# A change to a kernel

A Trainium2 kernel in raw Bass. Each change is traced through the code before it is run; then its result is given, and at the end why.

## The inputs

From the reference program:

~~~python
kernel_name = 'mk_seq_postln_d1_jaxref_r4_79ec0b'
_drawn_inputs = setup_inputs
def setup_inputs(seed: int=0):
    np.random.seed(seed)
    _w = jnp.asarray
    def _L0_attn_setup():
        import jax, jax.numpy as jnp
        import numpy as np
        H = 16
        DK = 128
        DV = 128
        M = 64
        EPS = 1e-05
        CLAMP = 32.0
        ROPE_BASE = 10000.0
        def _rope(x, cos, sin):
            x1, x2 = jnp.split(x, 2, axis=-1)
            return jnp.concatenate([x1 * cos - x2 * sin, x2 * cos + x1 * sin], axis=-1)
        key = jax.random.key(seed)
        ks = jax.random.split(key, 9)
        B, T, D = (1, 512, 512)
        sc = 0.02
        return {'hidden_states': jax.random.normal(ks[0], (B, T, D), jnp.float32), 'Wq': jax.random.normal(ks[1], (H * DK, D), jnp.float32) * sc, 'Wk': jax.random.normal(ks[2], (H * DK, D), jnp.float32) * sc, 'Wv': jax.random.normal(ks[3], (H * DV, D), jnp.float32) * sc, 'Wg': jax.random.normal(ks[4], (H * DV, D), jnp.float32) * sc, 'Wo': jax.random.normal(ks[5], (D, H * DV), jnp.float32) * sc, 'Ws1': jax.random.normal(ks[6], (16, D), jnp.float32) * sc, 'Ws2': jax.random.normal(ks[7], (H * M, 16), jnp.float32) * sc, 'bs2': jnp.zeros((H * M,), jnp.float32), 'g_norm_weight': jnp.ones((DV,), jnp.float32)}
    _L0_attn_in = _L0_attn_setup()
    def _L0_ffn_setup():
        import jax, jax.numpy as jnp
        import numpy as np
        key = jax.random.key(seed)
        k1, k2, k3, k4 = jax.random.split(key, 4)
        B, S, D_IN, D_OUT = (4, 1024, 512, 512)
        x = jax.random.normal(k1, (B, S, D_IN), dtype=jnp.float32)
        weight = jax.random.normal(k2, (D_OUT, D_IN), dtype=jnp.float32) * 0.02
        scale_weight = jax.random.uniform(k3, (D_OUT,), dtype=jnp.float32, minval=0.5, maxval=1.5)
        bias = jax.random.normal(k4, (D_OUT,), dtype=jnp.float32) * 0.02
        return {'x': x, 'weight': weight, 'scale_weight': scale_weight, 'bias': bias}
    _L0_ffn_in = _L0_ffn_setup()
    _d = {'L0_attn_hidden_states': _L0_attn_in['hidden_states'], 'L0_attn_Wq': _L0_attn_in['Wq'], 'L0_attn_Wk': _L0_attn_in['Wk'], 'L0_attn_Wv': _L0_attn_in['Wv'], 'L0_attn_Wg': _L0_attn_in['Wg'], 'L0_attn_Wo': _L0_attn_in['Wo'], 'L0_attn_Ws1': _L0_attn_in['Ws1'], 'L0_attn_Ws2': _L0_attn_in['Ws2'], 'L0_attn_bs2': _L0_attn_in['bs2'], 'L0_attn_g_norm_weight': _L0_attn_in['g_norm_weight'], 'L0_ffn_weight': _L0_ffn_in['weight'], 'L0_ffn_scale_weight': _L0_ffn_in['scale_weight'], 'L0_ffn_bias': _L0_ffn_in['bias']}
    _x0 = _d['L0_attn_hidden_states']
    _d['L0_attn_hidden_states'] = jax.random.normal(jax.random.fold_in(jax.random.key(seed), 1), (4, 512, 512), dtype=_x0.dtype)
    del _x0
    return _d
def setup_inputs(seed=0):
    import zlib
    import numpy as np
    out = dict(_drawn_inputs(seed))
    spreads = {'L0_attn_bs2': (0.0, 0.8), 'L0_attn_g_norm_weight': (1.0, 0.2)}
    factors = {'L0_attn_Wq': 8.0,
     'L0_attn_Wk': 8.0,
     'L0_attn_Ws1': 8.0,
     'L0_attn_Ws2': 8.0,
     'L0_ffn_bias': 3.39}
    for name, (base, spread) in spreads.items():
        noise = np.random.default_rng([zlib.crc32(name.encode()), seed]).standard_normal(out[name].shape)
        drawn = base * np.exp(spread * noise) if base else spread * noise
        out[name] = jnp.asarray(drawn.astype(out[name].dtype))
    for name, factor in factors.items():
        out[name] = (out[name] * factor).astype(out[name].dtype)
    return out
~~~

## The kernel

This version passes the check below. Parts that the changes do not touch are left out, as marked.

~~~python
from contextlib import ExitStack
import concourse.bass as bass
from concourse import mybir
P = 128
BATCH, T, D = 4, 512, 512
HEADS, DK, DV, M = 16, 128, 128, 64
RANK = 16
HG = 4
GROUPS = HEADS // HG
CB = T // P
CHUNKS = BATCH * CB
STEPS = GROUPS * CHUNKS
KT = D // P
F = HG * DK
H = HG * M
CLAMP, EPS = 32.0, 1e-5
SCALE = DK ** -0.5
WQ, WK, WV, WG, WO = range(5)
# ... lines 19 to 30 left out
def gated_slot_attention_block(nc, hs_cols, hs_rows, w_groups, ws1, small_in, ffn_w, ffn_scale, ffn_bias, out):
    with ExitStack() as ctx:
        def sb(name, cols, dt=F32):
# ... lines 34 to 36 left out
        def sem(name):
            return ctx.enter_context(nc.semaphore(name))
        x_dram = nc.dram_tensor("x_scratch", (1 + CHUNKS + STEPS, P, D), F32, kind="Internal").ap()
        w_hi = [sb(f"w_hi{m}", KT * F, F32R) for m in range(4)]
        w_lo = [sb(f"w_lo{m}", KT * F, F32R) for m in range(4)]
        wo_hi, wo_lo = sb("wo_hi", HG * D, F32R), sb("wo_lo", HG * D, F32R)
        w_raw = [sb(f"w_raw{s}", KT * F) for s in range(2)]
# ... lines 44 to 54 left out
        masked, o_sq, kT = [sb(n, F)[:, :] for n in ("masked", "o_sq", "kT")]
        gate = [sb(f"gate{s}", F)[:, :] for s in range(2)]
        kv = [sb(f"kv{s}", 2 * F)[:, :] for s in range(2)]
        prob, okT, s_clip = [sb(n, H)[:, :] for n in ("prob", "okT", "s_clip")]
        es = [sb(f"es{s}", H)[:, :] for s in range(2)]
        hs_raw = [sb(f"hs_raw{s}", KT * P) for s in range(2)]
        hs_hi = [sb(f"hs_hi{s}", KT * 2 * P, F32R) for s in range(2)]
        hs_lo = [sb(f"hs_lo{s}", KT * 2 * P, F32R) for s in range(2)]
        qT = [sb(f"qT{s}", HG * 2 * P) for s in range(2)]
# ... lines 64 to 69 left out
        pT, states, s1 = sb("pT", H), sb("states", 2 * H), sb("s1", H)
        o_gated = sb("o_gated", F)
        oT = sb("oT", 2 * F, F32R)
        oT_hi, oT_lo = oT[:, 0:F], oT[:, F:2 * F]
        ws2_low = oT
        part = [sb(f"part{s}", D) for s in range(2)]
        bank_qv, bank_kg, bank_t, bank_a, bank_c, bank_e = [
# ... lines 77 to 87 left out
        def o_of(h):
            start = 512 * (h % 2) + H + P * (h // 2)
            return bank_wo[:, start:start + P]
        def okT_of(h):
            rows, at = slice(64 * (h % 2), 64 * (h % 2) + 64), H + P * (h // 2)
            return bank_wo[rows, at:at + P]
# ... lines 94 to 101 left out
        x_row, x1, x1T_hi, x1T_lo = [quarters(t) for t in (w_raw[1], w_raw[0], w_hi[2], w_lo[2])]
        x1_bias, y_row, z = [[t[:, :] for t in four] for four in (
            (qT[0][:, 0:D], kv[0][:, 0:D], kv[1][:, 0:D], qT[0][:, D:2 * D]), (kT, kv[0][:, D:2 * D], kv[1][:, D:2 * D], o_sq), (gate[0], gate[1], masked, rope_a))]
        banks_T, banks_ffn = (bank_c, bank_e, bank_a, bank_s), (bank_qv, bank_kg, bank_t, bank_o)
        FIRST, SECOND = 0, 1
        STATS, MEAN_VAR, VAR_EPS, NEG_MEAN, RSTD, SHIFT, ROWS = range(7)
        norms = []
        for name in ("first", "second"):
            four = [sb(f"{name}_norm{s}", 12) for s in range(LAST)]
# ... lines 111 to 117 stand in the diff
        w_in = [sem(f"w_in{s}") for s in range(2)]
        halves_set, ones_set, ws2_made = sem("halves_set"), sem("ones_set"), sem("ws2_made")
        u_mm, u_hi_made, u_made = sem("u_mm"), sem("u_hi_made"), sem("u_made")
        ws1_hi_made, ws1_lo_made = sem("ws1_hi_made"), sem("ws1_lo_made")
        hs_hi_made, hs_lo_made = sem("hs_hi_made"), sem("hs_lo_made")
        w_hi_made, w_lo_made, wk_lo_made, wo_hi_made, wo_lo_made = [
            sem(n) for n in ("w_hi_made", "w_lo_made", "wk_lo_made", "wo_hi_made", "wo_lo_made")]
        q_mm, k_mm, v_mm, g_mm, s_mm, out_mm = [sem(n) for n in ("q_mm", "k_mm", "v_mm", "g_mm", "s_mm", "out_mm")]
        a_mm, okT_mm, w2_mm, o_mm, states_mm, esT_mm = [
            sem(n) for n in ("a_mm", "okT_mm", "w2_mm", "o_mm", "states_mm", "esT_mm")]
        kT_mm, pT_mm, ok_mm, oT_mm, s1_mm = [sem(n) for n in ("kT_mm", "pT_mm", "ok_mm", "oT_mm", "s1_mm")]
        s1_made, k_states_made = sem("s1_made"), sem("k_states_made")
        q_turned, q_summed, k_turned, k_summed = [sem(n) for n in ("q_turned", "q_summed", "k_turned", "k_summed")]
        kT_made, v_made, states_made, a_masked, w2_masked = [
            sem(n) for n in ("kT_made", "v_made", "states_made", "a_masked", "w2_masked")]
        th_made, gate_made, s_clipped, es_made, esT_made, cumsT_made = [
            sem(n) for n in ("th_made", "gate_made", "s_clipped", "es_made", "esT_made", "cumsT_made")]
        ok_scaled, ok_maxed, ok_shifted, prob_made, prob_summed, pT_made = [
            sem(n) for n in ("ok_scaled", "ok_maxed", "ok_shifted", "prob_made", "prob_summed", "pT_made")]
        o_squared, sq_summed, eps_scaled, var_made, rms_made, o_gated_made, o_norm_made = [
            sem(n) for n in ("o_squared", "sq_summed", "eps_scaled", "var_made", "rms_made", "o_gated_made",
                             "o_norm_made")]
        oT_hi_made, oT_lo_made, part_made = sem("oT_hi_made"), sem("oT_lo_made"), sem("part_made")
        bias_in, wf_scaled_made, wf_hi_made, wf_lo_made = [
            sem(n) for n in ("bias_in", "wf_scaled_made", "wf_hi_made", "wf_lo_made")]
        x_in = [sem(f"x_in{s}") for s in range(LAST)]
        z_out = [sem(f"z_out{s}") for s in range(LAST)]
        norm_sems = [[sem(f"{name}_{what}_made") for what in
                      ("stats", "mean_var", "var_eps", "neg_mean", "rstd", "shift", "rows")]
                     for name in ("first", "second")]
        biased_made, x1T_mm, x1T_hi_made, x1T_lo_made, ffn_mm, y_made = [
            sem(n) for n in ("biased_made", "x1T_mm", "x1T_hi_made", "x1T_lo_made", "ffn_mm", "y_made")]
# ... lines 150 to 156 left out
        def all_steps_in_line(body):
            for u in range(GROUPS * BATCH):
                g, b = divmod(u, BATCH)
                last = b == BATCH - 1
                changes = last and g < GROUPS - 1
                for c in range(CB):
                    body(u, g, b, c, changes, CB if changes or not last else CB - 1 - c)
        SLOT = {WQ: 1, WK: 0, WV: 1, WG: 0, WO: 0}
        def wo_in(g, b):
# ... lines 166 to 173 stand in the diff
        def in_pair(pair, j):
            buffer, e = pair_of(j)
            return pair[buffer][:, :].rearrange("p (k e t) -> p k e t", e=2, t=P)[:, :, e, :]
        def tiles_of(ap):
            return ap.rearrange("p (k t) -> p k t", t=P)
        def ws1_of(which):
            return ws1_split[:, :].rearrange("p (k e x) -> p k e x", e=2, x=64)[:, :, which, :]
        def ws1_tiles():
            return ws1_raw[:, :].rearrange("p (k x) -> p k x", x=64)
# ... lines 183 to 189 stand in the diff
            return ap.rearrange("p (h x) -> p h x", h=n)
        def over_heads(ap, n=HG):
            return ap.unsqueeze(1).broadcast_to([P, n, ap.shape[1]])
        def over_columns(ap, n):
            return ap.unsqueeze(2).broadcast_to([P, ap.shape[1], n])
        def last_phase(eng, lag_max, tick, begin=LAST, before=LAST, after={}):
            for t in range(begin, before):
# ... lines 197 to 206 left out
        def kv_of(slot, which):
            return kv[slot].rearrange("p (h e x) -> p h e x", e=2, x=P)[:, :, which, :]
# ... lines 209 to 212 left out
        def _(sp):
            def load_hs(slot, chunk):
                sp.dma_start(hs_raw[slot][:, :], hs_cols[chunk]).then_inc(hs_in[slot], 16)
            def load_x(slot, row):
                sp.dma_start(part[slot][:, :], row).then_inc(part_in[slot], 16)
            def load_w(m, g):
                sp.dma_start(w_raw[SLOT[m]][:, :], w_groups[g, m]).then_inc(w_in[SLOT[m]], 16)
            def w_split(hi, lo):
# ... lines 221 to 249 stand in the diff
                sp.wait_ge(norm_sems[FIRST][ROWS], j + (1 - LAST))
            def step(u, g, b, c, last, left):
                if left == CB - 1:
                    sp.dma_start(w_raw[1][:, :], ffn_w).then_inc(w_in[1], 16)
                    sp.dma_start(scale_row[:, :], ffn_scale.partition_broadcast(P)).then_inc(scale_in, 16)
                if left == 1:
                    sp.wait_ge(wf_hi_made, 1)
                    sp.wait_ge(wf_lo_made, 1)
                    for j in range(LAST):
                        load_row(j, j)
                if not left:
                    sp.wait_ge(k_summed, STEPS)
                    sp.dma_start(bias_row[:, :], ffn_bias.partition_broadcast(P)).then_inc(bias_in, 16)
                i = done(u, c)
                if i + 4 <= STEPS:
                    sp.wait_ge(hs_hi_made, i + 2)
                    sp.wait_ge(hs_lo_made, i + 2)
                    load_hs(c % 2, (i + 3) % CHUNKS)
                if c == 0 and last:
                    load_w(WQ, g + 1)
                if c == 3 and last:
                    sp.wait_ge(wk_lo_made, g + 1)
                    load_w(WG, g + 1)
                if c == 1 and left >= CB:
                    sp.wait_ge(wo_hi_made, u + 1)
                    sp.wait_ge(wo_lo_made, u + 1)
# ... lines 276 to 283 left out
                if stores > 0:
                    sp.wait_ge(stored[(c + 1) % 2], stores * 16)
                row = u * CB + c
                load_x((c + 1) % 2, hs_rows[row] if row < CHUNKS else x_dram[row + 1])
                if row:
                    sp.wait_ge(part_made, row)
                    sp.dma_start(x_dram[row + CHUNKS], part[c % 2][:, :]).then_inc(stored[c % 2], 16)
# ... lines 291 to 297 left out
            sp.wait_ge(part_made, STEPS)
            sp.dma_start(x_dram[STEPS + CHUNKS], part[0][:, :]).then_inc(stored[0], 16)
            for s in range(2):
                sp.wait_ge(stored[s], 16 * LOOP_STORES[s])
            with sp.Fori(2, CHUNKS // LAST) as r:
# ... lines 303 to 305 left out
            for s in range(LAST):
                sp.wait_ge(z_out[s], 16 * CHUNKS // LAST)
        @block.gpsimd
# ... lines 309 to 318 stand in the diff
                pool.tensor_tensor(qT[pair % 2][:, F * half:F * half + F], rope_a[:, :], rope_b[:, :], ALU.add
                                   ).then_inc(q_summed, 1)
# ... lines 321 to 328 stand in the diff
            hs_split(3)
            hs_split(4)
# ... lines 331 to 342 left out
            def o_norm(j):
# ... lines 344 to 347 left out
                pool.tensor_tensor(per_head(o_gated[:, :]), per_head(o_gated[:, :]), over_columns(rms[:, :], DV),
                                   ALU.mult).then_inc(o_norm_made, 1)
            def step(u, g, b, c, last, left):
# ... lines 351 to 357 left out
                if left:
# ... lines 359 to 361 left out
                    if last and c == 2:
                        pool.wait_ge(w_hi_made, g * 4 + 2)
                        pool.tensor_tensor(w_lo[WK][:, :], w_raw[SLOT[WK]][:, :], w_hi[WK][:, :].bitcast(F32),
                                           ALU.subtract).then_inc(wk_lo_made, 1)
# ... lines 366 to 376 left out
        def _(act):
            def copy(dst, src, scale=1.0):
                return act.activation(dst, src, ACT.Copy, scale=scale)
            def u_hi(n, chunks=1):
                act.wait_ge(u_mm, n)
                if n > chunks:
                    act.wait_ge(u_made, n - chunks)
                cols = slice(0, P * chunks)
                act.activation(u_rounded[:, cols], u_acc[:, cols], ACT.Identity, bias=one_row
                               ).then_inc(u_hi_made, chunks)
                copy(u_scaled[:, cols], u_acc[:, cols], u_of_own).then_inc(u_hi_made, chunks)
            def ws2_hi(a, b):
                copy(ws2_low[:, a:b], ws2_raw[:, a:b]).then_inc(ws2_made, 1)
# ... lines 390 to 404 stand in the diff
            def from_bank(dst, src, wait, n, made):
# ... lines 406 to 435 stand in the diff
                act.wait_ge(norm_sems[which][RSTD], j + 1)
                act.activation(shift[:, :], neg_mean[:, :], ACT.Copy, scale=rstd[:, 0:1]
                               ).then_inc(norm_sems[which][SHIFT], 1)
                act.wait_ge(norm_sems[which][SHIFT], j + 1)
                act.activation(dst, src, ACT.Identity, bias=shift[:, 0:1], scale=rstd[:, 0:1]
                               ).then_inc(norm_sems[which][ROWS], 1)
            def turned_x1(j, slot):
                act.wait_ge(x1T_mm, j + 1)
                copy(x1T_hi[slot], banks_T[slot][:, :]).then_inc(x1T_hi_made, 1)
# ... lines 445 to 458 left out
            def step(u, g, b, c, last, left):
                i, n = done(u, c), done(u, c, 1)
                if last and c == 3:
                    w_split(WV, next_raw_in(WV, g))
                if c % 2 and i + 4 <= STEPS:
                    hs_split(i + 3)
                if not left:
                    tick(1, 1)
# ... lines 467 to 472 stand in the diff
                    w_split(WQ, next_raw_in(WQ, g))
                if last and c == 3:
                    w_split(WG, next_raw_in(WG, g))
                if left == CB - 2:
                    act.wait_ge(wf_scaled_made, KT)
                    act.wait_ge(q_mm, STEPS)
                    copy(wf_hi[:, :], w_raw[1][:, :]).then_inc(wf_hi_made, 1)
# ... lines 480 to 483 left out
                if left:
                    exp_s((c + 1) % 2, n)
                    from_bank(kv_of((c + 1) % 2, 1), per_head(bank_qv[:, :]), v_mm, n, v_made)
                if last and c == 2:
                    w_split(WK, next_raw_in(WK, g))
                if c == 0:
# ... lines 490 to 492 left out
                    copy(wo_hi[:, :], w_raw[0][:, :], gn).then_inc(wo_hi_made, 1)
# ... lines 494 to 497 left out
                if left:
                    from_bank(esT[:, :], esT_acc, esT_mm, n, esT_made)
                    act.wait_ge(g_mm, n)
                    act.activation(gate[(c + 1) % 2][:, :], bank_kg[:, :], ACT.Tanh, scale=0.5).then_inc(th_made, 1)
# ... lines 502 to 505 left out
                act.activation(by_parity(o_sq[:, :]), paired(1), ACT.Square).then_inc(o_squared, 1)
                if c < CB - 1:
                    act.wait_ge(states_mm, carried(u, c))
                    copy(state_of(states, 0), state_of(bank_c, 0)).then_inc(k_states_made, 1)
                    copy(state_of(states, 1), state_of(bank_c, 1)).then_inc(states_made, 1)
# ... lines 511 to 515 left out
            last_phase(act, 4, tick, begin=5, before=2 * LAST)
        @block.vector
        def _(dve):
            def minus_hi(dst, src, hi):
                return dve.tensor_tensor(dst, src, hi.bitcast(F32), ALU.subtract)
            def u_lo(n, chunks=1):
                dve.wait_ge(u_hi_made, 2 * n)
                cols = slice(0, P * chunks)
                dve.scalar_tensor_tensor(u_all[:, P * (n - chunks):P * n], u_rounded[:, cols].bitcast(F32), u_of_hi,
                                         u_scaled[:, cols], ALU.mult, ALU.add).then_inc(u_made, chunks)
            def ws2_lo(a, b, n):
# ... lines 527 to 537 stand in the diff
                dve.tensor_tensor(rope_a[:, :].rearrange(halves, x=DK // 2), x,
                                  over_heads(cos_t[:, 64 * chunk:64 * chunk + 64], 2 * HG), ALU.mult)
                sins = sin_t[:, 128 * chunk:128 * chunk + 128]
# ... lines 541 to 545 left out
            def rotate_q(n, bank_in):
                pair, _ = half_of(n)
                at = slice(2 * P * (pair % 2), 2 * P * (pair % 2) + 2 * P)
                dve.wait_ge(q_mm, n)
                two_heads = "p (h t) -> p h t"
                dve.tensor_tensor(rope_a[:, :].rearrange(two_heads, h=2), bank_in[:, :].rearrange(two_heads, h=2),
                                  over_heads(cos_q[:, at], 2), ALU.mult)
                for to, off in ((slice(0, 64), slice(64, P)), (slice(64, P), slice(0, 64))):
                    last = dve.tensor_tensor(rope_b[to, :].rearrange(two_heads, h=2),
                                             bank_in[off, :].rearrange(two_heads, h=2),
                                             sin_q[to, at].unsqueeze(1).broadcast_to([64, 2, 2 * P]), ALU.mult)
                last.then_inc(q_turned, 1)
            def rotate_k(chunk, n):
                dve.wait_ge(k_mm, n)
                if n + 1 <= STEPS:
                    dve.wait_ge(q_summed, n + 1)
                else:
                    dve.wait_ge(k_summed, n - 1)
                rotate(chunk, bank_kg, k_turned, n)
            def w_split(m, n):
                dve.wait_ge(w_hi_made, n)
                minus_hi(w_lo[m][:, :], w_raw[SLOT[m]][:, :], w_hi[m][:, :]).then_inc(w_lo_made, 1)
            def w_split_half(m, n, half):
                dve.wait_ge(w_hi_made, n)
                cols = slice(KT * F // 2 * half, KT * F // 2 * (half + 1))
# ... lines 571 to 573 left out
            def lo(dst, src, hi, hi_made, n, made):
                dve.wait_ge(hi_made, n)
                minus_hi(dst, src, hi).then_inc(made, 1)
# ... lines 577 to 579 left out
            def make_gate(slot, n):
                dve.wait_ge(th_made, n)
                dve.scalar_tensor_tensor(gate[slot][:, :], gate[slot][:, :], 1.0, bank_kg[:, :], ALU.add, ALU.mult
                                         ).then_inc(gate_made, 1)
            def make_enz(slot, n, first):
# ... lines 585 to 587 left out
                for r in range(2):
                    initial = 0.0 if first else cumsT[1 - slot][:, P * r + P - 1:P * r + P]
                    cols = slice(P * r, P * r + P)
                    dve.tensor_tensor_scan(cumsT[slot][:, cols], ones[:, :], esT[:, cols], initial, ALU.mult, ALU.add
# ... lines 592 to 594 left out
            def mask_a(n):
                dve.wait_ge(a_mm, n)
                dve.tensor_tensor(per_head(masked[:, :]), per_head(bank_a[:, :]), over_heads(keep), ALU.mult
# ... lines 598 to 601 left out
                                  keep.unsqueeze(1).unsqueeze(1).broadcast_to([P, 2, 2, P]), ALU.mult
                                  ).then_inc(w2_masked, 1)
            first_lo(WQ)
# ... lines 605 to 625 stand in the diff
                for k in range(KT):
                    cols = slice(D * k, D * k + D)
                    dve.tensor_tensor(w_raw[1][:, cols], w_raw[1][:, cols], scale_row[:, :], ALU.mult
                                      ).then_inc(wf_scaled_made, 1)
            def split_ffn():
                dve.wait_ge(wf_hi_made, 1)
                minus_hi(wf_lo[:, :], w_raw[1][:, :], wf_hi[:, :]).then_inc(wf_lo_made, 1)
# ... lines 633 to 645 left out
            def tick(t, s, split=True):
                first, second, middle = [staged(t, s, lag) for lag in (0, 4, 2)]
                if first[2]:
                    j, slot, _ = first
                    dve.wait_ge(x_in[slot], (j - slot) * (16 // LAST) + 16)
                    stats(FIRST, slot, x_row[slot])
                if second[2]:
                    j, slot, _ = second
# ... lines 654 to 662 left out
                if middle[2] and split:
                    j, slot, _ = middle
# ... lines 665 to 671 left out
            def step(u, g, b, c, last, left):
                i, n = done(u, c), done(u, c, 1)
                if last and c == 3:
                    w_split_half(WV, g * 4 + 3, 0)
                if i + 2 <= STEPS:
                    dve.wait_ge(k_summed, i)
                    rotate_q(i + 2, bank_qv)
                if not left:
                    x1T_split(0, 0)
                dve.wait_ge(okT_mm, i)
                dve.scalar_tensor_tensor(okT, okT_acc, SCALE, enzT[:, :], ALU.mult, ALU.mult).then_inc(ok_scaled, 1)
                if i > 1:
# ... lines 684 to 689 stand in the diff
                dve.tensor_reduce(ok_max[:, :], per_head(ok_acc), AX.X, ALU.max).then_inc(ok_maxed, 1)
                dve.wait_ge(ok_maxed, i)
                dve.tensor_tensor(per_head(prob), per_head(ok_acc), over_columns(ok_max[:, :], M), ALU.subtract
# ... lines 693 to 695 left out
                if left:
                    rotate_k((c + 1) % CB, n)
                    clip(n)
                dve.wait_ge(prob_made, i)
                dve.tensor_reduce(p_sum[:, :], per_head(prob), AX.X, ALU.add).then_inc(prob_summed, 1)
                dve.wait_ge(pT_mm, i)
                dve.tensor_tensor(pT[:, :], bank_t[:, 0:H], enzT[:, :], ALU.mult).then_inc(pT_made, 1)
# ... lines 703 to 708 stand in the diff
                    w_split(WG, g * 4 + 4)
                if left == CB - 1:
# ... lines 711 to 718 left out
                if i > 1:
                    dve.wait_ge(out_mm, i - 1)
                    dve.wait_ge(part_in[c % 2], parts_of(c % 2, u * (CB // 2) + c // 2 + 1) * 16)
                    dve.tensor_tensor(part[c % 2][:, :], bank_a[:, :], part[c % 2][:, :], ALU.add
# ... lines 723 to 732 left out
                dve.tensor_tensor(by_parity(o_gated[:, :]), paired(1), by_parity(gate[c % 2]), ALU.mult
                                  ).then_inc(o_gated_made, 1)
                dve.tensor_reduce(sum_sq[:, :], per_head(o_sq[:, :]), AX.X, ALU.add).then_inc(sq_summed, 1)
                dve.wait_ge(sq_summed, i)
                dve.wait_ge(eps_scaled, i)
                dve.scalar_tensor_tensor(var[:, :], sum_sq[:, :], 4.0 / DV, eps_sum[:, :], ALU.mult, ALU.add
# ... lines 739 to 744 stand in the diff
                                             ALU.mult, ALU.subtract).then_inc(wo_lo_made, 1)
            all_steps_in_line(step)
            def last_oT():
                lo(oT_lo, bank_o[:, :], oT_hi, oT_hi_made, STEPS, oT_lo_made)
            def last_part():
                dve.wait_ge(out_mm, STEPS)
                dve.wait_ge(part_in[0], STEPS // 2 * 16)
                dve.tensor_tensor(part[0][:, :], bank_a[:, :], part[0][:, :], ALU.add).then_inc(part_made, 1)
# ... lines 753 to 756 left out
            last_phase(dve, 4, tick, begin=6, before=2 * LAST)
        @block.tensor
        def _(pe):
            def product(dst, lhs, rhs, start=True, stop=True, **kw):
                for n, (x, y) in enumerate(((lhs[0], rhs[0]), (lhs[0], rhs[1]), (lhs[1], rhs[0]))):
                    mm = pe.matmul(dst, x, y, start=start and n == 0, stop=stop and n == 2, **kw)
                return mm
            def cols(pair, a, n):
                return tuple(t[:, a:a + n] for t in pair)
            def chunk_tile(j, k):
                buffer, e = pair_of(j)
                return cols((hs_hi[buffer], hs_lo[buffer]), 2 * P * k + P * e, P)
            def project_q(n, dst, k):
                pair, half = half_of(n)
                hi, lo = cols((hs_hi[pair % 2], hs_lo[pair % 2]), 2 * P * k, 2 * P)
                for x in range(2):
                    w_cols = slice(F * k + P * (2 * half + x), F * k + P * (2 * half + x) + P)
                    out_cols = dst[:, 2 * P * x:2 * P * x + 2 * P]
                    pe.matmul(out_cols, w_hi[WQ][:, w_cols], hi, start=k == 0 and x == 0, stop=False,
                              skip_group_check=True)
                    pe.matmul(out_cols, w_hi[WQ][:, w_cols], lo, start=False, stop=False, skip_group_check=True)
                    mm = pe.matmul(out_cols, w_lo[WQ][:, w_cols], hi, start=False, stop=k == KT - 1,
                                   skip_group_check=True)
                return mm
# ... lines 781 to 797 left out
            def s2_of(h):
                at = 2 * P * (h // 2) + P
                return states[64 * (h % 2):64 * (h % 2) + 64, at:at + P]
            def qT_of(j, h):
                buffer, e = pair_of(j)
                return qT[buffer][:, 2 * P * h + P * e:2 * P * h + P * e + P]
            def scores(n):
                pe.wait_ge(kT_made, n)
                pe.wait_ge(q_summed, 2 * ((n - 1) // 2) + 2)
                for h in range(HG):
                    mm = pe.matmul(bank_a[:, P * h:P * h + P], kT[:, P * h:P * h + P], qT_of(n, h),
                                   start=True, stop=True)
                mm.then_inc(a_mm, 1)
            def low_rank_pair(n):
                pair, _ = half_of(n)
                for k in range(KT):
                    hi, lo = cols((hs_hi[pair % 2], hs_lo[pair % 2]), 2 * P * k, 2 * P)
                    pe.matmul(u_acc, ws1_split[:, P * k:P * k + P], hi, start=k == 0, stop=False,
                              skip_group_check=True)
# ... lines 817 to 851 stand in the diff
            turn_es(0, 1)
            pe.wait_ge(k_summed, 1)
            transposes(kv[0], apart=2 * P).then_inc(kT_mm, 1)
            pe.wait_ge(q_turned, 2)
            scores(1)
            def ffn(j, slot):
                pe.wait_ge(x1T_lo_made, j + 1)
                for k in range(KT):
                    mm = product(banks_ffn[slot][:, :], cols((x1T_hi[slot], x1T_lo[slot]), P * k, P),
                                 cols((wf_hi, wf_lo), D * k, D), start=k == 0, stop=k == KT - 1)
# ... lines 862 to 874 left out
            def step(u, g, b, c, last, left):
# ... lines 876 to 878 left out
                if i + 2 <= STEPS:
                    pair, _ = half_of(i + 2)
                    pe.wait_ge(hs_hi_made, 2 * pair + 2)
                    pe.wait_ge(hs_lo_made, 2 * pair + 2)
# ... lines 883 to 888 stand in the diff
                if has_low_rank(i):
                    pe.wait_ge(ws1_lo_made, 1)
# ... lines 891 to 900 left out
                for h in range(HG):
                    head = slice(P * h, P * h + P)
                    mm = pe.matmul(okT_of(h), es[now][:, M * h:M * h + M], masked[:, head], start=h < 2,
                                   stop=c == 0, skip_group_check=True)
                if c:
                    for h in range(HG):
                        mm = pe.matmul(okT_of(h), s1[:, M * h:M * h + M], qT_of(i, h), start=False, stop=True,
                                       skip_group_check=True)
                mm.then_inc(okT_mm, 1)
                if i > 1:
                    pe.wait_ge(o_norm_made, i - 1)
                    transposes(o_gated).then_inc(oT_mm, 1)
                if not left:
                    pe.wait_ge(esT_made, i)
                    turn_x1(1, 1)
                if left:
# ... lines 917 to 922 stand in the diff
                    pe.wait_ge(u_hi_made, 2 * (i + 3))
                for r in range(2):
                    mm = pe.transpose(ok_acc[:, P * r:P * r + P], okT[:, P * r:P * r + P], ident)
# ... lines 926 to 929 left out
                if left:
                    if last and c == CB - 1:
                        pe.wait_ge(ws2_made, 6)
                    u_cols = slice(P * (i % CHUNKS), P * (i % CHUNKS) + P)
# ... lines 934 to 936 left out
                        pe.wait_ge(q_turned, i + 2)
                    else:
# ... lines 939 to 944 stand in the diff
                    pe.wait_ge(oT_lo_made, i - 1)
                transposes(prob, HG // 2).then_inc(pT_mm, 1)
# ... lines 947 to 949 left out
                if i > 1:
                    for h in range(HG):
                        mm = product(bank_a[:, :], cols((oT_hi, oT_lo), P * h, P), cols((wo_hi, wo_lo), D * h, D),
# ... lines 953 to 958 left out
                for h in range(HG):
                    rows, at = slice(64 * (h % 2), 64 * (h % 2) + 64), slice(P * (h // 2), P * (h // 2) + P)
                    mm = pe.matmul(w2_of(h), esT[rows, at], pT[rows, at], start=True, stop=True)
                if c:
                    for h in range(HG):
                        rows, at = slice(64 * (h % 2), 64 * (h % 2) + 64), slice(P * (h // 2), P * (h // 2) + P)
                        mm = pe.matmul(o_of(h), pT[rows, at], s2_of(h), start=False, stop=False,
                                       skip_group_check=True)
                mm.then_inc(w2_mm, 1)
                if left:
                    pe.wait_ge(esT_made, i)
                    turn_es(nxt, n)
# ... lines 971 to 976 stand in the diff
                if not left:
                    pe.wait_ge(part_made, i - 1)
                    turn_x1(2, 2)
                pe.wait_ge(w2_masked, i)
                for h in range(HG):
                    head = slice(P * h, P * h + P)
                    mm = pe.matmul(o_of(h), masked[:, head], kv[now][:, 2 * P * h + P:2 * P * h + 2 * P], start=False, stop=True,
                                   skip_group_check=True)
                mm.then_inc(o_mm, 1)
                if c < CB - 1:
                    for h in range(HG):
                        mm = pe.matmul(bank_c[64 * (h % 2):64 * (h % 2) + 64, 2 * P * (h // 2):2 * P * (h // 2) + 2 * P],
                                       es[now][:, M * h:M * h + M], kv[now][:, 2 * P * h:2 * P * h + 2 * P],
                                       start=c == 0 and h < 2, stop=True, skip_group_check=True)
# ... lines 991 to 1021 left out
            last_phase(pe, 2, tick, begin=5, before=2 * LAST, after={5: lambda: pe.wait_ge(part_made, STEPS)})
def kernel(**inputs):
# ... lines 1024 to 1028 left out
    hs = arr("L0_attn_hidden_states").reshape(CHUNKS, P, D)
    hs_cols = hs.reshape(CHUNKS, P, KT, P).transpose(0, 3, 2, 1).reshape(CHUNKS, P, KT * P)
# ... lines 1031 to 1033 left out
    w_groups = np.stack([grouped(arr("L0_attn_" + n)) for n in ("Wq", "Wk", "Wv", "Wg")] + [wo], axis=1)
# ... lines 1035 to 1051 left out
    at = np.arange(P)
# ... lines 1053 to 1085 left out
~~~

## The check

Each version is built for the chip and then run in the instruction-level simulator with its race detector on. The run must end, and the outputs must be finite and agree with the reference within bounds. A version can fail by a data race, a semaphore race, a deadlock, NaN or inf, wrong values, a read of memory that it has not written, or a refusal by the build. The simulator fills memory that was never written with NaN and refuses most reads of bytes that still belong to an earlier tile.

## Change 1, to the kernel above

~~~diff
--- before.py
+++ after.py
@@ -111,7 +111,8 @@
             norms.append([[t[:, a:z] for t in four] for a, z in ((0, 6), (6, 8), (8, 9), (9, 10), (10, 11), (11, 12))])
         const_in, ws1_in, ws2_in, scale_in = sem("const_in"), sem("ws1_in"), sem("ws2_in"), sem("scale_in")
         part_in = [sem(f"part_in{s}") for s in range(2)]
-        first_in = [[sem(f"first_in{s}_{k}") for k in range(KT)] for s in range(2)]
+        first_in = [[sem(f"first_in{m}_{k}") for k in range(KT)] for m in range(4)]
+        first_hs_in = sem("first_hs_in")
         first_hi_made, first_lo_made = sem("first_hi_made"), sem("first_lo_made")
         stored = [sem(f"stored{s}") for s in range(2)]
         hs_in = [sem(f"hs_in{s}") for s in range(2)]
@@ -166,8 +167,12 @@
             return g * 6 + b + 1
         def next_raw_in(m, g):
             return g * 6 + (5 if m == WK else 6) if SLOT[m] == 0 else g * 2 + (1 if m == WQ else 2)
-        def first_quarter(m, k):
-            return slice(F * k, F * k + F), 16 * (1 if m in (WQ, WK) else 2), KT * m + k + 1
+        hs_first = part[0]
+        first_raw = [[w_raw[1][:, F * k:F * k + F] for k in range(KT)], [w_raw[0][:, F * k:F * k + F] for k in range(KT)],
+                     [kv[1][:, 0:F], kv[1][:, F:2 * F], qT[1][:, 0:F], qT[1][:, F:2 * F]],
+                     [o_sq, o_gated[:, :], states[:, :], gate[1]]]
+        def first_cols(k):
+            return slice(F * k, F * k + F)
         FFN_RAW_IN = 2 * GROUPS - 1
         def pair_of(j):
             return (j - 1) // 2 % 2, (j - 1) % 2
@@ -183,7 +188,7 @@
         def has_low_rank(i):
             return i % 2 == 1 and i + 3 <= CHUNKS
         def hs_loaded(j):
-            return 16 * ((j - 1) // 2 + 1)
+            return 16 * ((j - 1) // 2 + (1 if j % 2 == 0 else 0))
         def half_of(n):
             return (n - 1) // 2, (n - 1) % 2
         def per_head(ap, n=HG):
@@ -221,29 +226,29 @@
                 sp.wait_ge(w_hi_made, hi)
                 sp.wait_ge(w_lo_made, lo)
             def load_first(m, k):
-                cols, _, _ = first_quarter(m, k)
-                sp.dma_start(w_raw[SLOT[m]][:, cols], w_groups[0, m][:, cols]).then_inc(first_in[SLOT[m]][k], 16)
-            load_hs(0, 0)
+                sp.dma_start(first_raw[m][k], w_groups[0, m][:, first_cols(k)]).then_inc(first_in[m][k], 16)
+            sp.dma_start(hs_first[:, :], hs_cols[0]).then_inc(first_hs_in, 16)
+            load_first(WQ, 0)
             load_hs(1, 1)
-            for k in (0, 2):
-                load_first(WQ, k)
+            load_first(WQ, 2)
             for k in range(KT):
                 load_first(WK, k)
             sp.dma_start(small[:, 0:TABLE_COLS], small_in[:, 0:TABLE_COLS]).then_inc(const_in, 16)
             sp.dma_start(ws1_raw[:, :], ws1).then_inc(ws1_in, 16)
             for k in range(KT):
-                sp.wait_ge(first_lo_made, KT * WQ + k + 1)
                 load_first(WV, k)
             sp.dma_start(small[:, TABLE_COLS:], small_in[:, TABLE_COLS:]).then_inc(ws2_in, 16)
             for k in range(KT):
-                sp.wait_ge(first_lo_made, KT * WK + k + 1)
                 load_first(WG, k)
-            for slot in range(2):
-                sp.wait_ge(hs_lo_made, slot + 1)
-                sp.wait_ge(u_mm, slot + 1)
-                load_hs(slot, slot + 2)
-            sp.wait_ge(first_lo_made, KT * WG + KT)
+            load_hs(0, 2)
+            sp.wait_ge(q_mm, 2)
+            sp.wait_ge(u_mm, 2)
+            sp.wait_ge(hs_lo_made, 2)
+            load_hs(1, 3)
+            sp.wait_ge(k_mm, 1)
+            sp.wait_ge(first_lo_made, KT * WK + KT)
             load_w(WO, 0)
+            sp.wait_ge(g_mm, 1)
             def load_row(j, s):
                 sp.dma_start(x_row[s], x_dram[j + (1 + STEPS)]).then_inc(x_in[s], 16)
             def row_free(j):
@@ -309,10 +314,10 @@
         def _(pool):
             pool.memset(minus_half[:, :], -0.5).then_inc(halves_set, 1)
             pool.memset(ones[:, :], 1.0).then_inc(ones_set, 1)
-            def hs_split(j):
+            def hs_split(j, counted=1):
                 pool.wait_ge(hs_hi_made, j)
                 pool.tensor_tensor(in_pair(hs_lo, j), tiles_of(hs_raw[(j - 1) % 2][:, :]),
-                                   in_pair(hs_hi, j).bitcast(F32), ALU.subtract).then_inc(hs_lo_made, 1)
+                                   in_pair(hs_hi, j).bitcast(F32), ALU.subtract).then_inc(hs_lo_made, counted)
             def q_sum(n):
                 pair, half = half_of(n)
                 pool.wait_ge(q_turned, n)
@@ -321,8 +326,7 @@
             def k_sum(slot, n):
                 pool.wait_ge(k_turned, n)
                 pool.tensor_tensor(kv_of(slot, 0), per_head(rope_a[:, :]), per_head(rope_b[:, :]), ALU.add).then_inc(k_summed, 1)
-            hs_split(1)
-            hs_split(2)
+            hs_split(2, 2)
             q_sum(1)
             q_sum(2)
             k_sum(0, 1)
@@ -390,15 +394,14 @@
                 copy(ws2_raw[:, a:b], ws2_raw[:, a:b], w_of_own).then_inc(ws2_made, 1)
             def first_hi(m):
                 for k in range(KT):
-                    cols, loaded, _ = first_quarter(m, k)
-                    act.wait_ge(first_in[SLOT[m]][k], loaded)
-                    copy(w_hi[m][:, cols], w_raw[SLOT[m]][:, cols]).then_inc(first_hi_made, 1)
+                    act.wait_ge(first_in[m][k], 16)
+                    copy(w_hi[m][:, first_cols(k)], first_raw[m][k]).then_inc(first_hi_made, 1)
             def w_split(m, loads):
                 act.wait_ge(w_in[SLOT[m]], 16 * loads)
                 copy(w_hi[m][:, :], w_raw[SLOT[m]][:, :]).then_inc(w_hi_made, 1)
-            def hs_split(j):
+            def hs_split(j, counted=1):
                 act.wait_ge(hs_in[(j - 1) % 2], hs_loaded(j))
-                copy(in_pair(hs_hi, j), tiles_of(hs_raw[(j - 1) % 2][:, :])).then_inc(hs_hi_made, 1)
+                copy(in_pair(hs_hi, j), tiles_of(hs_raw[(j - 1) % 2][:, :])).then_inc(hs_hi_made, counted)
             def exp_s(slot, n):
                 act.wait_ge(s_clipped, n)
                 act.activation(es[slot][:, :], s_clip[:, :], ACT.Exp).then_inc(es_made, 1)
@@ -406,30 +409,29 @@
                 act.wait_ge(wait, n)
                 copy(dst, src).then_inc(made, 1)
             for k in (1, 3):
-                cols, _, _ = first_quarter(WQ, k)
-                act.dma_start(w_raw[SLOT[WQ]][:, cols], w_groups[0, WQ][:, cols]).then_inc(first_in[SLOT[WQ]][k], 16)
+                act.dma_start(first_raw[WQ][k], w_groups[0, WQ][:, first_cols(k)]).then_inc(first_in[WQ][k], 16)
             act.wait_ge(halves_set, 1)
             copy(sum_sq[:, :], minus_half[:, :])
-            hs_split(1)
-            hs_split(2)
+            hs_split(2, 2)
             first_hi(WQ)
             first_hi(WK)
             act.wait_ge(const_in, 16)
-            u_hi(1)
-            u_hi(2)
             first_hi(WV)
             act.wait_ge(ws2_in, 16)
             ws2_hi(0, H)
+            u_hi(1)
+            act.wait_ge(ws1_in, 16)
+            copy(ws1_of(0), ws1_tiles()).then_inc(ws1_hi_made, 1)
             first_hi(WG)
+            u_hi(2)
+            hs_split(3)
             exp_s(0, 1)
-            copy(ws1_of(0), ws1_tiles()).then_inc(ws1_hi_made, 1)
-            hs_split(3)
-            hs_split(4)
             from_bank(kv_of(0, 1), per_head(bank_qv[:, :]), v_mm, 1, v_made)
             act.wait_ge(g_mm, 1)
             act.activation(gate[0][:, :], bank_kg[:, :], ACT.Tanh, scale=0.5).then_inc(th_made, 1)
             from_bank(esT[:, :], esT_acc, esT_mm, 1, esT_made)
             from_bank(kT[:, :], bank_t[:, :], kT_mm, 1, kT_made)
+            hs_split(4)
             ws2_hi(H, GROUPS * H)
             def rows(which, j, slot, src, dst):
                 neg_mean, rstd, shift = [norms[which][k][slot] for k in (NEG_MEAN, RSTD, SHIFT)]
@@ -467,6 +469,8 @@
                 if has_low_rank(i):
                     u_hi(i + 3, 2)
                 if i > 1:
+                    if i == 2:
+                        act.wait_ge(ws2_made, 6)
                     from_bank(oT_hi, bank_t[:, :], oT_mm, i - 1, oT_hi_made)
                 if last and c == 1:
                     act.wait_ge(q_mm, i + 2)
@@ -527,11 +531,11 @@
                 dve.wait_ge(ws2_made, n)
                 dve.scalar_tensor_tensor(ws2_part[:, a:b], ws2_low[:, a:b].bitcast(F32), w_of_hi,
                                          ws2_raw[:, a:b], ALU.mult, ALU.add).then_inc(ws2_made, 1)
-            def first_lo(m):
-                for k in range(KT):
-                    cols, _, quarters_made = first_quarter(m, k)
-                    dve.wait_ge(first_hi_made, quarters_made)
-                    minus_hi(w_lo[m][:, cols], w_raw[SLOT[m]][:, cols], w_hi[m][:, cols]).then_inc(first_lo_made, 1)
+            def first_lo(m, begin=0, end=KT):
+                for k in range(begin, end):
+                    dve.wait_ge(first_hi_made, KT * m + k + 1)
+                    minus_hi(w_lo[m][:, first_cols(k)], first_raw[m][k], w_hi[m][:, first_cols(k)]
+                             ).then_inc(first_lo_made, 1)
             def rotate(chunk, bank_in, turned, n):
                 halves = "p (r x) -> p r x"
                 x = bank_in[:, :].rearrange(halves, x=DK // 2)
@@ -605,21 +609,21 @@
             first_lo(WK)
             dve.wait_ge(const_in, 16)
             rotate_q(1, bank_qv)
+            first_lo(WV, 0, 1)
             dve.wait_ge(q_summed, 1)
             rotate_q(2, bank_a)
             u_lo(1)
+            first_lo(WV, 1, 2)
+            rotate_k(0, 1)
+            ws2_lo(0, H, 2)
             u_lo(2)
-            first_lo(WV)
-            ws2_lo(0, H, 2)
-            rotate_k(0, 1)
             clip(1)
-            first_lo(WG)
+            first_lo(WV, 2, 4)
+            dve.wait_ge(ws1_hi_made, 1)
+            minus_hi(ws1_of(1), ws1_tiles(), ws1_of(0)).then_inc(ws1_lo_made, 1)
             make_enz(0, 1, True)
             make_gate(0, 1)
             mask_a(1)
-            dve.wait_ge(ws1_hi_made, 1)
-            minus_hi(ws1_of(1), ws1_tiles(), ws1_of(0)).then_inc(ws1_lo_made, 1)
-            ws2_lo(H, GROUPS * H, 5)
             def scale_ffn():
                 dve.wait_ge(w_in[1], 16 * FFN_RAW_IN)
                 dve.wait_ge(scale_in, 16)
@@ -684,6 +688,8 @@
                     lo(oT_lo, bank_t[:, :], oT_hi, oT_hi_made, i - 1, oT_lo_made)
                 if has_low_rank(i):
                     u_lo(i + 3, 2)
+                if i == 1:
+                    first_lo(WG, 0, 2)
                 if last and c == 3:
                     w_split_half(WV, g * 4 + 3, 1)
                 dve.wait_ge(ok_mm, i)
@@ -703,6 +709,8 @@
                 dve.wait_ge(prob_summed, i)
                 dve.scalar_tensor_tensor(eps_sum[:, :], p_sum[:, :], 4 * EPS, p_sum[:, :], ALU.mult, ALU.mult
                                          ).then_inc(eps_scaled, 1)
+                if i == 1:
+                    first_lo(WG, 2, 4)
                 if last and c == 1:
                     w_split(WQ, g * 4 + 1)
                 if last and c == 3:
@@ -739,6 +747,8 @@
                                          ).then_inc(var_made, 1)
                 if left:
                     mask_a(n)
+                if i == 1:
+                    ws2_lo(H, GROUPS * H, 5)
                 if c == 0:
                     dve.wait_ge(wo_hi_made, u + 1)
                     dve.scalar_tensor_tensor(wo_lo[:, :], w_raw[0][:, :], gn, wo_hi[:, :].bitcast(F32),
@@ -817,35 +827,41 @@
                     mm = pe.matmul(u_acc[0:64, :], ws1_split[:, P * k:P * k + 64], lo, start=False,
                                    stop=k == KT - 1, skip_group_check=True)
                 mm.then_inc(u_mm, 2)
-            def low_rank(slot):
+            def low_rank(hs):
                 for k in range(KT):
                     mm = pe.matmul(u_acc[64 * (k % 2):64 * (k % 2) + 64, 0:P], ws1_raw[:, 64 * k:64 * k + 64],
-                                   hs_raw[slot][:, P * k:P * k + P], start=k < 2, stop=k >= 2, skip_group_check=True)
+                                   hs[:, P * k:P * k + P], start=k < 2, stop=k >= 2, skip_group_check=True)
                 mm.then_inc(u_mm, 1)
             def first_project(m, dst):
                 for k in range(KT):
-                    pe.wait_ge(first_lo_made, KT * m + k + 1)
-                    mm = product(dst[:, :], chunk_tile(1, k), cols((w_hi[m], w_lo[m]), F * k, F),
-                                 start=k == 0, stop=k == KT - 1)
+                    pe.wait_ge(first_in[m][k], 16)
+                    mm = pe.matmul(dst[:, :], hs_first[:, P * k:P * k + P], first_raw[m][k], start=k == 0,
+                                   stop=k == KT - 1)
                 return mm
-            pe.wait_ge(hs_hi_made, 2)
-            pe.wait_ge(hs_lo_made, 2)
+            pe.wait_ge(first_hs_in, 16)
             for k in range(KT):
-                pe.wait_ge(first_lo_made, KT * WQ + k + 1)
-                for n, dst in ((1, bank_qv), (2, bank_a)):
-                    mm = project_q(n, dst, k)
-                    if k == KT - 1:
-                        mm.then_inc(q_mm, 1)
+                pe.wait_ge(first_in[WQ][k], 16)
+                for e, hs in enumerate((hs_first, hs_raw[1])):
+                    if k == 0 and e == 1:
+                        pe.wait_ge(hs_in[1], hs_loaded(2))
+                    for n, dst in ((1, bank_qv), (2, bank_a)):
+                        for x in range(2):
+                            head = slice(P * (2 * (n - 1) + x), P * (2 * (n - 1) + x) + P)
+                            at = P * (2 * x + e)
+                            mm = pe.matmul(dst[:, at:at + P], first_raw[WQ][k][:, head], hs[:, P * k:P * k + P],
+                                           start=k == 0 and at == 0, stop=k == KT - 1, skip_group_check=True)
+                        if k == KT - 1 and e == 1:
+                            mm.then_inc(q_mm, 1)
             first_project(WK, bank_kg).then_inc(k_mm, 1)
             pe.wait_ge(ws1_in, 16)
-            low_rank(0)
-            pe.wait_ge(u_hi_made, 2)
-            low_rank(1)
+            low_rank(hs_first)
             pe.wait_ge(const_in, 16)
             pe.wait_ge(q_turned, 1)
             first_project(WV, bank_qv).then_inc(v_mm, 1)
+            pe.wait_ge(u_hi_made, 2)
+            low_rank(hs_raw[1])
             pe.wait_ge(ws2_made, 3)
-            pe.wait_ge(u_made, 2)
+            pe.wait_ge(u_made, 1)
             pe.matmul(slots_acc, u_all[:, 0:P], ws2_part[:, 0:H], start=True, stop=True).then_inc(s_mm, 1)
             pe.wait_ge(k_turned, 1)
             first_project(WG, bank_kg).then_inc(g_mm, 1)
@@ -883,6 +899,8 @@
                     pe.wait_ge(v_made, i)
                     if last and c == 2:
                         w_ready(g * 4 + 1, g * 3 + 1)
+                    if i == 1:
+                        pe.wait_ge(first_lo_made, KT * WQ + KT)
                     for k in range(KT):
                         mm = project_q(i + 2, bank_qv, k)
                     mm.then_inc(q_mm, 1)
@@ -917,6 +935,8 @@
                     pe.wait_ge(gate_made, i)
                     if last and c == CB - 1:
                         pe.wait_ge(wk_lo_made, g + 1)
+                    if i == 1:
+                        pe.wait_ge(first_lo_made, KT * WK + KT)
                     project(WK, bank_kg, n).then_inc(k_mm, 1)
                 pe.wait_ge(ok_scaled, i)
                 if has_low_rank(i):
@@ -939,6 +959,8 @@
                         pe.wait_ge(v_made, i)
                     if last and c == CB - 1:
                         w_ready(g * 4 + 3, g * 3 + 2)
+                    if i == 1:
+                        pe.wait_ge(first_lo_made, KT * WV + KT)
                     project(WV, bank_qv, n).then_inc(v_mm, 1)
                 pe.wait_ge(prob_made, i)
                 if i > 1:
@@ -971,6 +993,8 @@
                     pe.wait_ge(k_turned, n)
                     if last and c == CB - 1:
                         w_ready(g * 4 + 4, g * 3 + 3)
+                    if i == 1:
+                        pe.wait_ge(first_lo_made, KT * WG + KT)
                     project(WG, bank_kg, n).then_inc(g_mm, 1)
                     pe.wait_ge(k_summed, n)
                     transposes(kv[nxt], apart=2 * P).then_inc(kT_mm, 1)
~~~

### Trace

1. The diff, hunk by hunk.
- `first_in` becomes 4×4 semaphores, and `first_hs_in` is new.
- `hs_first = part[0]`. `first_raw` maps WQ to w_raw[1], WK to w_raw[0], WV to kv[1] and qT[1], WG to o_sq, o_gated, states and gate[1].
- `hs_loaded` is recounted.
- SP: load order and waits.
- Pool and ACT: `hs_split(2, 2)`, and no split of chunk 1.
- ACT: `first_hi` sources, order of u_hi, ws1 and hs_split, and `ws2_made` >= 6 at i == 2.
- DVE: `first_lo` by range, WG halves inside step 1, `ws2_lo(H, ...)` at the end of step 1.
- PE: raw F32 first projections, a new Q loop, `low_rank` moved, `u_made` lowered to 1, four `first_lo_made` waits at i == 1.

2. Shapes. F = 512. kv[1] and qT[1] hold 1024 columns each, which is two quarters. o_sq, o_gated and gate[1] hold 512, and states holds 2·256 = 512. part[0] has D = 512 = KT·P. All are F32 SBUF. The matmuls are 128x128 by 128x512 F32, one bank each, and the Trainium skill (TensorE: Matmul & The Clock Gate) allows 512 moving columns for every dtype. About nine semaphores are added.

3. `hs_in` counts. Slot 0 now receives chunk indices 2, 4, ...: j=3 wants 16·(1+0) = 16, and j=5 wants 32. Slot 1 receives 1, 3, 5: j=2 wants 16, j=4 wants 32, j=6 wants 48. The second load on slot 1 follows `q_mm` 2, `u_mm` 2 and `hs_lo_made` 2, so both earlier waits on 16 (PE and ACT) have passed. Counts and ordering agree.

4. Is the unwritten half of hs_hi[0] and hs_lo[0] (chunk 1) read? PE's old readers were `project_q(1)`, `project_q(2)` and `chunk_tile(1)`, all replaced. Step 1 uses `project_q(3)`, pair 1, and `low_rank_pair(3)`, pair 1. The K, V and G projections have n=2; `project` itself is left out, but its chunk is n, so e=1. `hs_hi_made` goes 2, 3, 4, and the step waits for 4. No read of chunk 1 is visible.

5. New Q loop. For dst bank_qv: k=0, e=0, x=0 has at=0 with start; then at=256 (x=1), at=128 and 384 (e=1), all without start. The start clears the bits of the whole bank, so the others overwrite at k=0 and accumulate for k=1..3 (Trainium skill, PSUM). The layout 2P·x + P·e matches `project_q`. `q_mm` rises to 1 then 2, each after its bank's last matmul. bank_a is treated the same.

6. Does a later writer hit a raw weight too early?
- qT[1] is written by `q_sum(3)` after `q_turned` 3. DVE runs `first_lo(WV, 2, 4)` before `rotate_q(3)`, and that needs `q_mm` 3 from PE, after V. DVE is strict FIFO by the Trainium skill.
- kv[1]: ACT's V copy waits `v_mm` 2, and PE waited `first_lo_made` 12 before it. k_sum follows `k_turned` 2, later in DVE order.
- gate[1]: ACT's Tanh waits `g_mm` 2, which is behind `first_lo_made` 16.
- o_sq and states are written after o_mm and `states_mm`, behind the same wait of 16.
- o_gated is written by DVE after its own `first_lo(WG, 0, 2)`, with the data depending on PE work after G.
All are ordered.

7. part[0] is first reloaded at c=1 of u=0, and SP has passed `sp.wait_ge(g_mm, 1)`, the last PE read of hs_first. At c=0 the load goes to part[1]. w_raw[0] is overwritten by WO after `k_mm` 1 and `first_lo_made` 8. w_raw[1] is next written after the same 8 and `q_mm` 2. Closed.

8. `first_lo_made` and `first_hi_made` run Q, K, V, G on both engines, so KT·m+k+1 is right. PE waits 4, 8, 12 and 16 in step 1, each before the matching w_hi/w_lo use.

9. Deadlock in the prelude? ACT: hs_split(2), Q, K, V, ws2_hi, u_hi(1) on `u_mm` 1, ws1, G, u_hi(2). PE: Q, K, low_rank, `q_turned` 1, V, `u_hi_made` 2, low_rank, `ws2_made` 3, `u_made` 1. DVE: u_lo(1), rotate_k(1) on `q_summed` 2, ws2_lo, u_lo(2), clip(1). None waits on a later item of another, and the raw loads all issue before SP's first wait. Step 1: DVE's `first_lo(WG, 2, 4)` itself waits only on ACT's prelude; DVE's earlier waits on PE in step 1 end at `pT_mm` 1, ahead of G in PE order. No cycle.

10. `ws2_made`: 1 and 2 by ACT, 3 by DVE, 4 and 5 by ACT, 6 by DVE. Could ACT's second batch satisfy PE's wait for 3? ACT reaches `ws2_hi(H, ...)` only after `g_mm` 1, later than that wait in PE order. ws2_low is oT, so an early oT_hi write would destroy unread data; the new `act.wait_ge(ws2_made, 6)` at i == 2 stops that. DVE reaches the sixth increment at the end of step 1 without needing ACT's step 2.

11. `u_made` lowered to 1. s_mm for n=1 reads u_all[:, 0:P], which is u_made 1. For n=2 PE has waited `u_hi_made` >= 8, and `u_hi(4, 2)` itself waits `u_made` >= 2, so columns P:2P are written.

12. Bank question: s_mm may now run while ACT's u_hi(2) reads u_acc. If slots_acc shared u_acc's bank, that would be a collision. The bank assignments are left out. In the step the `u_hi_made` wait stands before the ok_acc transposes, which suggests ok_acc is u_acc's bank; no printed line puts slots_acc there. The esT transposes follow exp_s(0,1), which ACT issues after u_hi(2), so they are ordered either way. The question stays open but unsupported.

13. Weighing: no certain fault. The riskiest access is the late ws2_low read against oT_hi, closed by `act.wait_ge(ws2_made, 6)`, together with the raw WG quarters, closed by the `first_lo_made` 16 wait. The residual risk is the unseen bank of slots_acc, which would be a race. The forecast is a pass.

Verdict before the run: it passes the check (chance of passing: 82 in 100).

### Result

The version passed the check. It also gave the right result on a Trainium2 chip.

## Why change 1 passed

A near version failed with a data race:

~~~text
RaceCondition: Single-core race (core 0)
WRITE(oT) without proper synchronization with prior op READ(oT) which is DVE instruction #59, but this WRITE is only synchronized with DVE instructions through #58.
[cut]
~~~

From that version to this one:

~~~diff
--- before.py
+++ after.py
@@ -470,4 +470,6 @@
                     u_hi(i + 3, 2)
                 if i > 1:
+                    if i == 2:
+                        act.wait_ge(ws2_made, 6)
                     from_bank(oT_hi, bank_t[:, :], oT_mm, i - 1, oT_hi_made)
                 if last and c == 1:
~~~

The easiest break is the buffer shared through `ws2_low = oT`. The change moves `ws2_lo(H, GROUPS * H, 5)` from the DVE prelude to the end of step 1, after `mask_a(n)`. That call reads `ws2_low[:, a:b].bitcast(F32)`. In step 2, ACT writes the same bytes through `from_bank(oT_hi, ...)`.

Before the change, `oT_mm` at 1 covered the read: it depends on o_gated from DVE's step 1, later in DVE order than the prelude. After the move, the read comes later than the DVE work behind `oT_mm`.

The near version shows this. It lacks only `if i == 2:` and `act.wait_ge(ws2_made, 6)`, and the message reports a WRITE of oT ordered through DVE #58 but not with READ #59. Likely #59 is the moved `ws2_lo`, #58 the `mask_a(2)` before it, and the write the oT_hi copy.

Value 6 is exact: ACT makes 1 and 2, DVE 3, ACT 4 and 5, and the moved call waits for 5 and makes 6. DVE reaches it without needing ACT's step 2, so the wait makes no cycle. The deciding rule, that a write must be ordered after the last read of the bytes it replaces, comes from the message; the alias comes from the code.

The trace in hindsight. The forecast was right. Step 10 decided it: it names `ws2_low` as oT, counts `ws2_made` to 6 and names the new wait as what stops the early oT_hi write. It does not say that `oT_mm` alone had covered the read before the move. One sentence of step 2 is too broad: only the K, V and G first projections are 128x128 by 128x512. The new Q matmuls have 128 moving columns, and `low_rank` has 64 stationary and 128 moving columns. All stay within the limit, so the conclusion stands. The recounts agree: `hs_loaded` gives 16 for j=3 and 32 for j=4 and j=5; `first_lo_made` is waited at 4, 8, 12 and 16; nine semaphores are added; `u_hi_made` is waited at 8 in step 1. Step 12 rested on left-out bank assignments, and step 4 partly on the left-out `project`. The pass settles both for the checker; the chip run shows a right result, not that every timing is safe.

To carry over. When a read of an aliased buffer is moved later on its engine, check whether the semaphore that the next writer of those bytes waits on still comes after that read. If it does not, look for a wait on the moved instruction's own increment and recount its value.
